# A change to a kernel

A Trainium2 kernel in raw Bass. Each change is traced through the code before it is run; then its result is given, and at the end why.

## The inputs

The reference program's inputs, by name, type and shape:

~~~text
x: float32 [10000, 512]
src: int32 [5000]
dst: int32 [5000]
edge_attr_64: float32 [5000, 64]
L0_gnn_W_e: float32 [64, 512]
L0_gnn_b_e: float32 [512]
L0_gnn_W1: float32 [512, 1024]
L0_gnn_b1: float32 [1024]
L0_gnn_g1: float32 [1024]
L0_gnn_beta1: float32 [1024]
L0_gnn_W2: float32 [1024, 512]
L0_gnn_b2: float32 [512]
L0_gnn_g2: float32 [512]
L0_gnn_beta2: float32 [512]
L0_gnn_eps: float32 []
L0_ffn_controller: float32 [512, 16, 4]
L0_ffn_f1: float32 [512, 16, 4, 32]
L0_ffn_f2: float32 [16, 4, 32, 512]
~~~

## The kernel

This version passes the check below. Parts that the changes do not touch are left out, as marked.

~~~python
import numpy as np
import concourse.bass as bass
from concourse import mybir
from contextlib import ExitStack
F32 = mybir.dt.float32
F32R = mybir.dt.float32r
I32 = mybir.dt.int32
ALU = mybir.AluOpType
ACT = mybir.ActivationFunctionType
AX = mybir.AxisListType
N, H = 10000, 512
E, ED = 5000, 64
P = 128
KH = H // P
F = 2 * H
KF = F // P
EPS = 1e-5
# ... lines 18 to 24 stand in the diff
CW = 500
NCH = N // CW
SUB = 4
RT = CW // SUB
GT = 16
NE, NS, FF = 16, 4, 32
ES = NE * NS
GB = P // GT
TB = 8
BW = TB * P
NB = -(-N // BW)
NT = -(-N // P)
TL = NT - (NB - 1) * TB
F2P = 4
QB = ES // GT
GH = GB // 2
HP = P // 2
XB = 2
def wait_apart(eng, met, *waits):
    found = [(sem, value if isinstance(value, int) else eng.to_reg(value)) for sem, value in waits]
    eng.wait_ge(*met)
    for sem, value in found:
        eng.wait_ge(sem, value)
def edge_aggregate(nc, sem, psum, ident, x, src, dst, edge_attr, W_e, b_e, agg, W1, w1, vectors, vec, w2, first):
    with ExitStack() as ctx:
        def sb(name, shape, dt=F32):
            return ctx.enter_context(nc.sbuf_tensor(name, shape, dt))
        zeros = first["at"][0][:, :, :].rearrange("p j h -> p (j h)")
        web = sb("web", [ED + 1, H])
        before = sb("before", [P, EW * EP])
        trash, mhalf = sb("trash", [P, EW]), sb("mhalf_e", [P, EW])
        scol, dcol = sb("scol", [P, ET], I32), sb("dcol", [P, ET], I32)
        ea = sb("ea", [EP, ET, ED])
        dcolf, cnt = sb("dcolf", [P, ET]), sb("cnt", [P, ET])
# ... lines 59 to 69 stand in the diff
        wld, const = sem("edge_w_loaded"), sem("edge_const")
        zeroed = [sem(f"zeroed{i}") for i in range(ZQ)]
        vld, w1ld, w1h, w1l = sem("vectors_loaded"), sem("w1_loaded"), sem("w1_hi_done"), sem("w1_lo_done")
# ... lines 73 to 91 stand in the diff
                sp.wait_ge(const, 2)
                sp.dma_start(scol[0:EP, :], src.rearrange("(p i) -> p i", i=ET)).then_inc(lds, 16)
                sp.dma_start(dcol[0:EP, :], dst.rearrange("(p i) -> p i", i=ET)).then_inc(ldd, 16)
                attr = edge_attr.rearrange("(p i) d -> p i d", i=ET)
                for p0, p1 in ((0, EP // 16 * 16), (EP // 16 * 16, EP)):
                    sp.dma_start(ea[p0:p1, :, :], attr[p0:p1]).then_inc(lde, 16)
                sp.dma_start(web[0:ED, :], W_e).then_inc(wld, 16)
                sp.dma_start(web[ED:ED + 1, :], b_e.rearrange("(a n) -> a n", a=1)).then_inc(wld, 16)
                sp.wait_ge(zr, 1)
                for i, (c0, c1) in enumerate(pieces):
                    if i >= ZQ:
                        sp.wait_ge(zeroed[i % ZQ], 16 * (i // ZQ))
# ... lines 104 to 109 stand in the diff
                        sp.dma_start(vec[name][:, :], vectors[name].rearrange("(m p) -> p m", p=P)).then_inc(vld, 16)
# ... lines 111 to 116 stand in the diff
                sp.wait_ge(sca, 16 * ET)
                rows = agg[0:CW, :].rearrange("(j p) h -> p j h", p=RT)
                for j in range(SUB):
                    for p0, p1 in ((0, RT // 16 * 16), (RT // 16 * 16, RT)):
                        sp.dma_start(first["at"][0][p0:p1, j, :], rows[p0:p1, j, :]).then_inc(first["ldj"][j], 16)
            @block.scalar
            def _(act):
                def attributes(w):
                    act.wait_ge(tpr, w + 1)
# ... lines 126 to 140 stand in the diff
                    for t in window(w):
                        act.wait_ge(cpr, t + 1)
# ... lines 143 to 154 stand in the diff
                nc.gpsimd.memset(scol[:, :], 0).then_inc(const, 1)
                nc.gpsimd.iota(dcol[:, :].rearrange("p (w i) -> p w i", i=EW), pattern=[[0, EN], [P, EW]], base=N,
# ... lines 157 to 163 stand in the diff
                nc.gpsimd.memset(mhalf[:, :], -0.5).then_inc(const, 1)
                pool.wait_ge(const, 6)
                nc.gpsimd.memset(eaT[ED:ED + 1, :, :], 1.0).then_inc(const, 1)
                pool.wait_ge(const, 7)
                nc.gpsimd.memset(cnt[:, :], 0.0).then_inc(const, 1)
                pool.wait_ge(const, CONST)
                def gather(w):
                    if w >= XW:
                        pool.wait_ge(mhr, EW * (w - XW + 1))
# ... lines 173 to 179 stand in the diff
                    pool.wait_ge(vpe, w + 1)
                    nc.gpsimd.tensor_tensor(rs[0:EP, a:b], ve[0:EP, a:b], mhalf[0:EP, :], ALU.pow).then_inc(rst, 1)
                def scatter(w):
                    pool.wait_ge(ix, w + 1)
                    if w >= 1:
                        pool.wait_ge(sca, 16 * EW * w)
                    for t in window(w):
                        pool.wait_ge(cbr, t + 1)
                        nc.gpsimd.indirect_dma_start(
                            out=agg, out_offset=bass.IndirectOffsetOnAxis(ap=idx[:, t:t + 1], axis=0),
                            in_=comb[:, t % (2 * EW), :], in_offset=None, compute_op=ALU.add).then_inc(sca, 16)
# ... lines 191 to 197 stand in the diff
                for w in range(EN):
# ... lines 199 to 206 stand in the diff
                                                ALU.pow).then_inc(first["rst"], 1)
            @block.vector
            def _(dve):
                nc.vector.memset(zeros[:, :], 0.0).then_inc(zr, 1)
                nc.vector.memset(comb[:, :, :], 0.0).then_inc(zr, 1)
                dve.wait_ge(ldd, 16)
                dve.wait_ge(const, CONST)
                nc.vector.tensor_copy(dcolf[:, :], dcol[:, :]).then_inc(dcf, 1)
                dve.wait_ge(dcf, 1)
                dve.wait_ge(zr, 2)
                def matches(w):
                    a, b = w * EW, (w + 1) * EW
                    dve.wait_ge(drp, w + 1)
                    if w >= 3:
# ... lines 221 to 276 stand in the diff
                for k in range(KH):
                    split_weight(nc.vector, w1["whole"], w1["hi"], w1["lo"], w1h, w1l, k)
                dve.wait_ge(w1l, KH)
                dve.wait_ge(vld, 16 * len(vec))
                nc.vector.tensor_scalar_add(first["ope"][:, :], vec["eps"][:, :], 1.0).then_inc(first["opr"], 1)
                dve.wait_ge(first["opr"], 1)
                chunk_normalize(nc, dve, first, 0, 0)
            @block.tensor
            def _(pe):
                def turn(w):
                    if w >= 1:
                        pe.wait_ge(etr, w)
                    for t in window(w):
                        j = t % EW
                        last = nc.tensor.transpose(tp[0:ED, j * EP:(j + 1) * EP], ea[:, t, :], ident[0:EP, 0:EP])
                    last.then_inc(tpr, 1)
                def spread(w):
                    if w >= 1:
                        pe.wait_ge(sl, EW * w)
                    for t in window(w):
                        j = t % EW
                        last = nc.tensor.transpose(drow[0:EP, j * EP:(j + 1) * EP], dcolf[0:EP, t:t + 1].to_broadcast([EP, EP]),
                                                   ident[0:EP, 0:EP])
                    last.then_inc(drp, 1)
                def embed(w):
                    pe.wait_ge(etr, w + 1)
                    for t in window(w):
                        j = t % EW
                        if t >= EW:
                            pe.wait_ge(prr, t - EW + 1)
                        nc.tensor.matmul(emb[t % EW][0:EP, :], eaT[:, w % 2, j * EP:(j + 1) * EP], web[:, :],
                                         start=True, stop=True).then_inc(emr, 1)
                def add_up(w):
                    pe.wait_ge(mlr, EW * (w + 1))
                    for t in window(w):
                        j = t % EW
                        if t >= 2:
                            pe.wait_ge(cbr, t - 1)
                        for i in range(j, EW):
                            s = (w % 2) * EW + i
                            pick = sel[w % 3][i][0:EP, j * EP:(j + 1) * EP]
                            nc.tensor.matmul(cps[t % 2][0:EP, :], pick, mhi[0:EP, s, :], start=(i == j), stop=False)
                            last = nc.tensor.matmul(cps[t % 2][0:EP, :], pick, mlo[0:EP, s, :], start=False,
                                                    stop=(i == EW - 1))
                        last.then_inc(cpr, 1)
                pe.wait_ge(dcf, 1)
                spread(0)
                pe.wait_ge(lde, 32)
                turn(0)
                pe.wait_ge(wld, 32)
                pe.wait_ge(const, CONST)
                spread(1)
                embed(0)
                for w in range(EN):
                    if w + 2 < EN:
                        spread(w + 2)
                    if w + 1 < EN:
                        turn(w + 1)
                        embed(w + 1)
                    add_up(w)
def chunk_statistics(nc, dve, first, c, b):
    xt, st, mv, ve = first["xt"], first["st"], first["mv"], first["ve"]
    dve.wait_ge(first["ldx"][b], (c - b) * 16 + 32)
    for j in range(SUB):
        nc.vector.bn_stats(st[0:RT, j, :], xt[b][0:RT, j, :]).then_inc(first["bst"], 1)
    for j in range(SUB):
        wait_apart(dve, (first["ldx"][b], 32), (first["bst"], c * SUB + j + 1))
        nc.vector.bn_aggr(mv[0:RT, j, :], st[0:RT, j, :]).then_inc(first["bag"], 1)
    dve.wait_ge(first["bag"], c * SUB + SUB)
    nc.vector.tensor_scalar_add(ve[0:RT, :], mv[0:RT, :, 1], EPS).then_inc(first["vpe"], 1)
def chunk_normalize(nc, dve, first, c, b):
    xt, ht, mv, rs, rse = first["xt"], first["ht"], first["mv"], first["rs"], first["rse"]
    dve.wait_ge(first["rst"], c + 1)
    nc.vector.tensor_scalar(rse[0:RT, :], rs[0:RT, :], first["ope"][0:RT, 0:1], None, ALU.mult).then_inc(first["rsd"], 1)
    dve.wait_ge(first["rsd"], c + 1)
    if not (isinstance(c, int) and c < 1):
        dve.wait_ge(first["tpr"], c * KH)
    for j in range(SUB):
        nc.vector.tensor_scalar(ht[0:RT, j, :], xt[b][0:RT, j, :], mv[0:RT, j, 0:1], rse[0:RT, j:j + 1],
                                ALU.subtract, ALU.mult).then_inc(first["nrm"], 1)
def split_weight(dve, whole, hi, lo, hi_done, lo_done, k):
# ... lines 358 to 360 left out
    nc_v.tensor_tensor(lo[:, k, :], whole[:, k, :], hi[:, k, :].bitcast(F32), ALU.subtract).then_inc(lo_done, 1)
# ... lines 362 to 370 left out
def gnn_up(nc, sem, psum, ident, mhalf, x, agg, w1, vec, h1T, stats1, W2, w2, first, norm):
    with ExitStack() as ctx:
        def sb(name, shape, dt=F32):
            return ctx.enter_context(nc.sbuf_tensor(name, shape, dt))
        whi, wlo = w1["hi"], w1["lo"]
        b1c = vec["b1"]
        xt, ht, ve, rs = first["xt"], first["ht"], first["ve"], first["rs"]
        at = first["at"]
# ... lines 379 to 384 left out
        ldx = first["ldx"]
# ... lines 386 to 388 left out
        vpe, rst, nrm, tpr = first["vpe"], first["rst"], first["nrm"], first["tpr"]
# ... lines 390 to 392 left out
        def span(c):
            return bass.ds(c * CW, CW)
# ... lines 395 to 403 left out
        with nc.Block() as block:
            @block.sync
            def _(sp):
                def load(c, b):
                    if not static(c, 2):
                        sp.wait_ge(hrd, (c - 1) * SUB)
                    for table, to, done in ((x, xt, ldx), (agg, at, lda)):
# ... lines 411 to 436 left out
            def _(pool):
                def root(c, b):
                    pool.wait_ge(vpe, c + 1)
                    nc.gpsimd.tensor_tensor(rs[0:RT, :], ve[0:RT, :], mhalf[0:RT, 0:SUB], ALU.pow).then_inc(rst, 1)
                def body(c, b):
                    root(c, b)
                    if isinstance(c, int) and c <= 2:
# ... lines 444 to 447 left out
                        for k in half:
                            pool.wait_ge(w2h, k + 1)
                            nc.gpsimd.tensor_tensor(w2["lo"][:, k, :], w2["whole"][:, k, :],
                                                    w2["hi"][:, k, :].bitcast(F32), ALU.subtract).then_inc(w2l, 1)
# ... lines 452 to 455 left out
            def _(dve):
                def prepare(c, b):
                    if not static(c, 1):
                        chunk_statistics(nc, dve, first, c, b)
                        chunk_normalize(nc, dve, first, c, b)
                        dve.wait_ge(lda[b], c * 16 if b == 0 else (c - b) * 16 + 32)
                    for j in range(SUB):
                        if static(c, 1):
                            dve.wait_ge(first["ldj"][j], 32)
                        dve.wait_ge(nrm, c * SUB + j + 1)
                        nc.vector.tensor_tensor(ht[0:RT, j, :], ht[0:RT, j, :], at[b][0:RT, j, :], ALU.add).then_inc(hrd, 1)
                def low(c, b):
                    if not static(c, 2):
                        dve.wait_ge(mmr, (c - 1) * KF)
                    for k in range(KH):
                        dve.wait_ge(hir, c * KH + k + 1)
                        nc.vector.tensor_tensor(hlo[b][:, k, :], tb[k][:, 0:CW], hhi[b][:, k, :].bitcast(F32),
                                                ALU.subtract).then_inc(lor, 1)
                def stats(c, b, m0, m1):
                    for m in range(m0, m1):
                        dve.wait_ge(evr, c * KF + m + 1)
                        nc.vector.bn_stats(stats1[:, m, bass.ds(c * 6, 6)], h1o[b][:, m, :]).then_inc(str_, 1)
# ... lines 478 to 491 left out
            def _(act):
                def high(c, b):
                    if not static(c, 2):
                        act.wait_ge(mmr, (c - 1) * KF)
                    for k in range(KH):
                        act.wait_ge(tpr, c * KH + k + 1)
                        nc.scalar.activation(hhi[b][:, k, :], tb[k][:, 0:CW], ACT.Copy).then_inc(hir, 1)
                def evict(c, b, m0, m1):
# ... lines 500 to 505 left out
                    for m in range(m0, m1):
                        act.wait_ge(mmr, c * KF + m + 1)
                        nc.scalar.activation(h1o[b][:, m, :], mb[m % 4][:, 0:CW], ACT.Identity,
                                             bias=b1c[:, m:m + 1]).then_inc(evr, 1)
# ... lines 510 to 519 left out
            def _(pe):
                def turn(c, b):
                    if static(c, 1):
                        for j in range(SUB):
                            pe.wait_ge(hrd, j + 1)
                            for k in range(KH):
                                last = nc.tensor.transpose(tb[k][:, j * RT:(j + 1) * RT],
                                                           ht[0:RT, j, k * P:(k + 1) * P], ident[0:RT, 0:RT])
# ... lines 528 to 532 left out
                    for k in range(KH):
                        for j in range(SUB):
                            last = nc.tensor.transpose(tb[k][:, j * RT:(j + 1) * RT], ht[0:RT, j, k * P:(k + 1) * P],
# ... lines 536 to 571 left out
def norm_root(nc, pool, norm, mhalf):
    pool.wait_ge(norm["vpe"], 1)
    nc.gpsimd.tensor_tensor(norm["rs"][:, :], norm["ve"][:, :], mhalf[:, 0:norm["n"]], ALU.pow).then_inc(norm["rst"], 1)
def norm_finish(nc, dve, norm, gam, bet, n):
    mv, ve, rs, sc, sh = norm["mv"], norm["ve"], norm["rs"], norm["sc"], norm["sh"]
# ... lines 577 to 579 left out
    nc.vector.tensor_tensor(sc[:, :], gam[:, :], rs[:, :], ALU.mult).then_inc(norm["scr"], 1)
    dve.wait_ge(norm["scr"], 1)
    nc.vector.tensor_tensor(rs[:, :], mv[:, :, 0], sc[:, :], ALU.mult).then_inc(norm["tmr"], 1)
    dve.wait_ge(norm["tmr"], 1)
    nc.vector.tensor_tensor(sh[:, :], bet[:, :], rs[:, :], ALU.subtract).then_inc(norm["shr"], 1)
    dve.wait_ge(norm["shr"], 1)
def gnn_down(nc, sem, psum, ident, mhalf, h1T, vec, w2, h2T, stats2, norm, norm2, f1, f1s, wf1, h2first, ldh2):
    with ExitStack() as ctx:
        def sb(name, shape, dt=F32):
            return ctx.enter_context(nc.sbuf_tensor(name, shape, dt))
# ... lines 590 to 603 left out
        def span(c):
            return bass.ds(c * CW, CW)
# ... lines 606 to 615 left out
        with nc.Block() as block:
# ... lines 617 to 649 left out
            def _(dve):
                def low(c, b):
                    if not static(c, 2):
                        dve.wait_ge(mmr, (c - 1) * KH)
                    for k in range(KF):
                        dve.wait_ge(hir, c * KF + k + 1)
                        nc.vector.tensor_tensor(alo[b][:, k, :], aw[:, k, :], ahi[b][:, k, :].bitcast(F32),
                                                ALU.subtract).then_inc(lor, 1)
                def stats(c, b, m0=0, m1=KH):
                    for m in range(m0, m1):
                        dve.wait_ge(evr, c * KH + m + 1)
                        nc.vector.bn_stats(stats2[:, m, bass.ds(c * 6, 6)], h2o[b][:, m, :]).then_inc(str_, 1)
# ... lines 662 to 675 left out
            def _(act):
                act.wait_ge(norm["shr"], 1)
                def nonlinear(c, b):
# ... lines 679 to 682 left out
                    for k in range(KF):
# ... lines 684 to 687 left out
                        nc.scalar.activation(aw[:, k, :], h1[b][:, k, :], ACT.Silu, bias=sh[:, k:k + 1],
                                             scale=sc[:, k:k + 1]).then_inc(awr, 1)
                        act.wait_ge(awr, c * KF + k + 1)
                        nc.scalar.activation(ahi[b][:, k, :], aw[:, k, :], ACT.Copy).then_inc(hir, 1)
                def evict(c, b):
# ... lines 693 to 695 left out
                    for m in range(KH):
                        act.wait_ge(mmr, c * KH + m + 1)
                        nc.scalar.activation(h2o[b][:, m, :], psum[(4 * b + m)][:, 0:CW], ACT.Identity,
                                             bias=b2c[:, m:m + 1]).then_inc(evr, 1)
# ... lines 700 to 722 left out
def mixture(nc, sem, psum, ident, mhalf, x, h2T, x1d, controller, f1s, f2, out, stats2, norm2, wf1, h2first, ldh):
    with ExitStack() as ctx:
        def sb(name, shape, dt=F32):
            return ctx.enter_context(nc.sbuf_tensor(name, shape, dt))
        f2s = sb("f2s", [P, NE, H])
# ... lines 728 to 734 left out
        x1 = [sb(f"x1_{i}", [P, H]) for i in range(XB)]
        st, mv = sb("st2", [P, 6]), sb("mvx", [P, 2])
        ve, rs = sb("vex", [P, 1]), sb("rsx", [P, 1])
        xn = [sb(f"xn2_{i}", [P, H]) for i in range(2)]
        xhi = [sb(f"xn2_hi{i}", [P, H], F32R) for i in range(2)]
        xlo = [sb(f"xn2_lo{i}", [P, H], F32R) for i in range(2)]
# ... lines 741 to 746 left out
        ihi = [sb(f"inter_hi{i}", [P, H], F32R) for i in range(QB)]
        ilo = [sb(f"inter_lo{i}", [P, H], F32R) for i in range(QB)]
        x1b = [sb(f"x1_back{i}", [P, H]) for i in range(2)]
# ... lines 750 to 767 left out
        bst, bag, vpe, rst = sem("x1_stats"), sem("x1_meanvar"), sem("x1_var_eps"), sem("x1_rstd")
# ... lines 769 to 780 left out
        def row(k, j):
            if k * TB + j >= (NB - 1) * TB:
                j += (k - (NB - 1)) * TB
                return N - TL * P + j * P
# ... lines 785 to 962 left out
        with nc.Block() as block:
            @block.sync
            def _(sp):
# ... lines 966 to 968 left out
                def load_h(k, p):
# ... lines 970 to 973 left out
                    sp.dma_start(h2[p % 2][:, :, 0:width], h2T[:, :, bass.ds(row(k, 2 * p), width)].rearrange("m p n -> p m n"))\
                        .then_inc(ldh[p % 2], 16)
                def load_x(k, j):
# ... lines 977 to 979 left out
                    sp.dma_start(x1[t % XB][:, :], x[bass.ds(row(k, j), P), :]).then_inc(ldx[t % XB], 16)
                def store_x1(k, j):
                    t = k * TB + j
                    sp.wait_ge(x1r, t + 1)
                    sp.dma_start(x1d[bass.ds(t * P, P), :], x1[t % XB][:, :]).then_inc(x1s[t % XB], 16)
                def load_back(kb, j):
# ... lines 986 to 991 left out
                    sp.dma_start(x1b[j % 2][:, :], x1d[bass.ds(t * P, P), :]).then_inc(ldb[j % 2], 16)
                def store_out(kb, j):
                    t = kb * TB + j
                    sp.wait_ge(otr, t + 1)
                    sp.dma_start(out[bass.ds(row(kb, j), P), :], x1b[j % 2][:, :]).then_inc(ots[j % 2], 16)
# ... lines 997 to 1022 left out
            def _(pool):
# ... lines 1024 to 1030 left out
                def root(k, j):
                    t = k * TB + j
                    pool.wait_ge(vpe, t + 1)
                    nc.gpsimd.tensor_tensor(rs[:, :], ve[:, :], mhalf[:, 0:1], ALU.pow).then_inc(rst, 1)
                def split(k, j):
# ... lines 1036 to 1040 left out
                    nc.gpsimd.tensor_tensor(xlo[j % 2][:, :], xn[j % 2][:, :], xhi[j % 2][:, :].bitcast(F32),
                                            ALU.subtract).then_inc(xlr, 1)
# ... lines 1043 to 1047 left out
                def body(k, kb):
                    for what, n in schedule(k, kb):
                        if what == "keep":
                            keep(k, n)
                        if what == "stats":
                            root(k, n)
# ... lines 1054 to 1060 left out
            def _(dve):
                def constants_front():
# ... lines 1063 to 1075 left out
                    nc.vector.tensor_scalar(mtg[:, :], gid[:, 0:GH], pqf[:, 0:1], None, ALU.is_equal).then_inc(cstv, 1)
                def constants_back():
                    dve.wait_ge(cstv, CONSTA)
                    nc.vector.tensor_scalar(mrt[:, :], tgid[:, :], pqf[:, 1:2], None, ALU.is_equal).then_inc(cstv, 1)
                    for i in range(2):
                        half = slice(i * ES, (i + 1) * ES)
                        nc.vector.tensor_scalar(rep[half, :], repf[half, :], pqf[half, 2 + i:3 + i], None, ALU.is_equal)\
                            .then_inc(cstv, 1)
                def new_tile(k, j):
# ... lines 1085 to 1087 left out
                    nc.vector.tensor_tensor(x1[t % XB][:, :], x1[t % XB][:, :], bA[:, :], ALU.add).then_inc(x1r, 1)
                def statistics(k, j):
                    t = k * TB + j
                    dve.wait_ge(x1r, t + 1)
                    nc.vector.bn_stats(st[:, :], x1[t % XB][:, :]).then_inc(bst, 1)
                    dve.wait_ge(bst, t + 1)
                    nc.vector.bn_aggr(mv[:, :], st[:, :]).then_inc(bag, 1)
                    dve.wait_ge(bag, t + 1)
                    nc.vector.tensor_scalar_add(ve[:, :], mv[:, 1:2], EPS).then_inc(vpe, 1)
                def normalize(k, j):
                    t = k * TB + j
                    dve.wait_ge(rst, t + 1)
                    if not static(t, 2):
                        dve.wait_ge(t2, t - 1)
                        dve.wait_ge(xlr, t - 1)
                    nc.vector.tensor_scalar(xn[t % 2][:, :], x1[t % XB][:, :], mv[:, 0:1], rs[:, 0:1],
                                            ALU.subtract, ALU.mult).then_inc(xnr, 1)
                def select(k, p):
# ... lines 1106 to 1110 left out
                    nc.vector.tensor_tensor(lg3, bL[0:n, :].rearrange("p (g t) -> p g t", t=GT),
                                            tie[0:n, :].unsqueeze(1).to_broadcast([n, GB, GT]), ALU.add).then_inc(lgr, 1)
# ... lines 1113 to 1118 left out
                    nc.vector.tensor_tensor(pn[q % 2][0:n, :].rearrange("p (g t) -> p g t", t=GT), lg3,
                                            mx[0:n, :].unsqueeze(2).to_broadcast([n, GB, GT]), ALU.is_equal).then_inc(pnr, 1)
                def spread(k, p):
# ... lines 1122 to 1125 left out
                    nc.vector.tensor_tensor(pbd[:, 0:n, :, :].rearrange("p a e g -> p (a e) g"),
                                            bP[:, 0:n * ES].unsqueeze(2).to_broadcast([P, n * ES, GH]),
                                            mtg[:, :].unsqueeze(1).to_broadcast([P, n * ES, GH]), ALU.mult).then_inc(pbr, 1)
                def back_rows(kb, j):
# ... lines 1130 to 1135 left out
                    nc.vector.tensor_tensor(rbd[j % 2][:, :, :], bI[2 + j % 2][:, :].rearrange("p (b t) -> p b t", t=P),
                                            mrt[:, :].unsqueeze(1).to_broadcast([P, QB, P]), ALU.mult).then_inc(rr, 1)
                def inter_low(kb, u):
# ... lines 1139 to 1142 left out
                    nc.vector.tensor_tensor(ilo[b][:, :], bI[b][:, :], ihi[b][:, :].bitcast(F32),
                                            ALU.subtract).then_inc(ilr, 1)
                def result(kb, j):
# ... lines 1146 to 1148 left out
                    nc.vector.tensor_tensor(x1b[j % 2][:, :], bF[:, :], x1b[j % 2][:, :], ALU.add).then_inc(otr, 1)
                def body(k, kb):
                    for what, n in schedule(k, kb):
# ... lines 1152 to 1160 left out
                        if what == "norm":
                            normalize(k, n)
# ... lines 1163 to 1183 left out
            def _(act):
                act.wait_ge(norm2["shr"], 1)
                def nonlinear(k, p, c0, c1):
# ... lines 1187 to 1189 left out
                    for c in range(c0, c1):
                        nc.scalar.activation(h2[p % 2][:, c, 0:width], h2[p % 2][:, c, 0:width], ACT.Silu, bias=sh[:, c:c + 1],
                                             scale=sc[:, c:c + 1]).then_inc(gr, 1)
                def to_yT(k, j, c, r):
                    t = k * TB + j
                    act.wait_ge(yp, t * KH + c + r + 1)
                    nc.scalar.activation(yT[:, c:c + 2, :, j * GB + r * GH:j * GB + (r + 1) * GH],
                                         bY[c // 2][r][:, :].rearrange("p (c e g) -> p c e g", c=2, g=GH), ACT.Copy).then_inc(yr, 1)
                def body(k, kb):
                    for what, n in schedule(k, kb):
# ... lines 1200 to 1208 left out
                        if what == "unit":
# ... lines 1210 to 1213 left out
                            nc.scalar.activation(ihi[b][:, :], bI[b][:, :], ACT.Copy).then_inc(ihr, 1)
                        if what == "turn_x":
# ... lines 1216 to 1219 left out
                            nc.scalar.activation(xT[:, n % 2, :, :], bB[:, :].rearrange("p (k n) -> p k n", n=P),
                                                 ACT.Copy).then_inc(xTr, 1)
                        if what == "inner":
# ... lines 1223 to 1225 left out
                            for s in range(1, NS, 2):
                                relu(nc.scalar.activation, n[1], s, ACT.Relu).then_inc(ina, 1)
# ... lines 1228 to 1380 left out
def gnn_mixture(nc, x, src, dst, edge_attr, W_e, b_e, W1, b1, g1, beta1, W2, b2, g2, beta2, eps,
                controller, f1, f2, out):
    agg = nc.dram_tensor("aggregate", [N + TRASH, H], F32, kind="Internal").ap()
    h1T = nc.dram_tensor("h1T", [KF, P, N], F32, kind="Internal").ap()
    h2T = nc.dram_tensor("h2T", [KH, P, N], F32, kind="Internal").ap()
    x1d = nc.dram_tensor("x1", [NB * BW, H], F32, kind="Internal").ap()
    with ExitStack() as ctx:
# ... lines 1388 to 1391 left out
        def sem(name):
            return ctx.enter_context(nc.semaphore(name))
# ... lines 1394 to 1397 left out
        with nc.Block() as block:
            @block.gpsimd
            def _(pool):
                nc.gpsimd.memset(ident[:, :], 0.0).then_inc(identity, 1)
                pool.wait_ge(identity, 1)
                nc.gpsimd.affine_select(out=ident[:, :], in_=ident[:, :], compare_op=ALU.not_equal, fill=1.0,
# ... lines 1404 to 1413 left out
        def norm_buffers(ctx, name, n):
            part = {"n": n, "mv": ctx.enter_context(nc.sbuf_tensor(f"{name}_mv", [P, n, 2], F32))}
            for what in ("ve", "rs", "sc", "sh"):
                part[what] = ctx.enter_context(nc.sbuf_tensor(f"{name}_{what}", [P, n], F32))
            part["agr"], part["vpe"], part["rst"] = sem(f"{name}_agg"), sem(f"{name}_var_eps"), sem(f"{name}_rstd")
            part["scr"], part["tmr"], part["shr"] = sem(f"{name}_scale"), sem(f"{name}_mean_scaled"), sem(f"{name}_shift")
            return part
        def first_buffers(ctx, wide):
            def sb(name, shape):
                return ctx.enter_context(nc.sbuf_tensor(name, shape, F32))
            xt0, ht, xt1, at1 = [wide[:, i, :].rearrange("p (j h) -> p j h", j=SUB) for i in range(4)]
            part = {"xt": [xt0, xt1], "at": [sb("at0", [P, SUB, H]), at1], "ht": ht,
                    "comb": wide[:, 2:4, :].rearrange("p a (t h) -> p (a t) h", h=H), "st": sb("st", [P, SUB, 6]), "mv": sb("mv", [P, SUB, 2]),
                    "ope": sb("one_plus_eps", [P, 1])}
            for what in ("ve", "rs", "rse"):
# ... lines 1429 to 1431 left out
            part["bst"], part["bag"], part["vpe"] = sem("xstats"), sem("xmeanvar"), sem("xvar_eps")
# ... lines 1433 to 1440 left out
        with nc.sbuf_tensor("stats1", [P, KF, NCH * 6], F32) as stats1, ExitStack() as second:
            norm1 = norm_buffers(second, "norm1", KF)
            w2 = split_buffers(second, "w2", KF, H)
            with ExitStack() as first:
                w1 = split_buffers(first, "w1", KH, F)
                whole = first.enter_context(nc.sbuf_tensor("weight_whole", [P, KH * F], F32))
                w1["whole"] = whole[:, :].rearrange("p (k n) -> p k n", k=KH)
                w2["whole"] = whole[:, :].rearrange("p (k n) -> p k n", k=KF)
                chunk = first_buffers(first, f1s)
                edge_aggregate(nc, sem, psum, ident, x, src, dst, edge_attr, W_e, b_e, agg, W1, w1, vectors, vec, w2, chunk)
                gnn_up(nc, sem, psum, ident, mhalf, x, agg, w1, vec, h1T, stats1, W2, w2, chunk, norm1)
# ... lines 1452 to 1456 left out
def kernel(**inputs):
# ... lines 1458 to 1467 left out
    args.append(nc.dram_tensor("out_0", (N, H), F32, kind="ExternalOutput").ap())
# ... lines 1469 to 1471 left out
~~~

## The check

Each version is built for the chip and then run in the instruction-level simulator with its race detector on. The run must end, and the outputs must be finite and agree with the reference within bounds. A version can fail by a data race, a semaphore race, a deadlock, NaN or inf, wrong values, a read of memory that it has not written, or a refusal by the build. The simulator fills memory that was never written with NaN and refuses most reads of bytes that still belong to an earlier tile.

## Change 1, to the kernel above

~~~diff
--- before.py
+++ after.py
@@ -18,7 +18,7 @@
 EP, ET = 125, 40
 EW = 4
 EN = ET // EW
-XW = 4
+XW = 6
 ZQ = 3
 ZC = 2048
 TRASH = EW * P
@@ -59,11 +59,11 @@
         away, gone = sb("away", [P, ET]), sb("gone", [P, ET])
         idx = sb("idx", [P, ET], I32)
         eaT = sb("eaT", [ED + 1, 2, EW * EP])
-        xg = sb("xg", [P, XW * EW, H])
+        xg = sb("xg", [P, (XW - 2) * EW, H])
+        groups = [xg[:, w * EW:(w + 1) * EW, :] for w in range(XW - 2)] + [first["xt"][0], first["ht"]]
         st, mv = sb("est", [P, ET, 6]), sb("emv", [P, ET, 2])
         ve, rs, nb = sb("eve", [P, ET]), sb("ers", [P, ET]), sb("enb", [P, ET])
         sel = [[sb(f"sel{i}_{j}", [P, (j + 1) * EP], F32R) for j in range(EW)] for i in range(3)]
-        scr = [sb(f"scr{j}", [P, (j + 1) * EP]) for j in range(EW)]
         comb = first["comb"]
         mhi, mlo = w2["hi"], w2["lo"]
         tp, drow, emb, cps = psum[0], psum[1], psum[2:6], psum[6:8]
@@ -73,19 +73,20 @@
         lds, ldd, lde = sem("src_loaded"), sem("dst_loaded"), sem("attr_loaded")
         gat = [sem(f"rows_gathered{i}") for i in range(XW)]
         sca = sem("rows_added")
-        zr, dcf, drp, sl, ct = sem("zeros_ready"), sem("dstf"), sem("dst_row_psum"), sem("sel_ready"), sem("cnt_ready")
+        zr, dcf, drp, sl = sem("zeros_ready"), sem("dstf"), sem("dst_row_psum"), sem("sel_ready")
         aw, gn, ix = sem("away_ready"), sem("gone_ready"), sem("idx_ready")
+        nmr = sem("normalized")
         bst, bag, vpe, rst, nbr = sem("estats"), sem("emeanvar"), sem("evar_eps"), sem("erstd"), sem("emean_rstd")
-        prr, msr, mhr, mlr = sem("pre_ready"), sem("msg_ready"), sem("msg_hi_ready"), sem("msg_lo_ready")
+        prr, mhr, mlr = sem("pre_ready"), sem("msg_hi_ready"), sem("msg_lo_ready")
         tpr, etr, emr, cpr, cbr = sem("ea_transposed"), sem("eaT_ready"), sem("emb_ready"), sem("comb_psum"), sem("comb_ready")
         CONST = 8
-        flat = agg.rearrange("a b -> (a b)").rearrange("(p c) -> p c", p=P)
+        flat = agg[0:N, :].rearrange("a b -> (a b)").rearrange("(p c) -> p c", p=P)
         cols = flat.shape[1]
         pieces = [(c, min(c + ZC, cols)) for c in range(0, cols, ZC)]
         def window(w):
             return range(w * EW, (w + 1) * EW)
-        def slot(t):
-            return t % (XW * EW)
+        def rows_of(t):
+            return groups[t // EW % XW][:, t % EW, :]
         with nc.Block() as block:
             @block.sync
             def _(sp):
@@ -104,6 +105,7 @@
                     sp.dma_start(flat[:, c0:c1], zeros[:, 0:c1 - c0]).then_inc(zeroed[i % ZQ], 16)
                 for i in range(ZQ):
                     sp.wait_ge(zeroed[i], 16 * len(pieces[i::ZQ]))
+                sp.wait_ge(sca, 16 * EW * 3)
                 sp.dma_start(w1["whole"][:, :, :], W1.rearrange("(k p) n -> p k n", p=P)).then_inc(w1ld, 16)
                 with nc.allow_non_contiguous_dma(reason="vectors by channel"):
                     for name in ("b1", "g1", "beta1", "b2", "g2", "beta2"):
@@ -111,6 +113,7 @@
                 sp.dma_start(vec["eps"][:, :], vectors["eps"].rearrange("(a n) -> a n", a=1).to_broadcast([P, 1]))\
                     .then_inc(vld, 16)
                 rows = x[0:CW, :].rearrange("(j p) h -> p j h", p=RT)
+                sp.wait_ge(mlr, EW * (XW - 1))
                 for p0, p1 in ((0, RT // 16 * 16), (RT // 16 * 16, RT)):
                     sp.dma_start(first["xt"][0][p0:p1, :, :], rows[p0:p1]).then_inc(first["ldx"][0], 16)
                 sp.wait_ge(vld, 16 * len(vec))
@@ -126,15 +129,17 @@
                     if w >= 2:
                         act.wait_ge(emr, EW * (w - 1))
                     nc.scalar.activation(eaT[0:ED, w % 2, :], tp[0:ED, 0:EW * EP], ACT.Copy).then_inc(etr, 1)
+                def normalize(w):
+                    act.wait_ge(nbr, w + 1)
+                    for t in window(w):
+                        nc.scalar.activation(rows_of(t)[0:EP, :], rows_of(t)[0:EP, :], ACT.Identity, bias=nb[0:EP, t:t + 1],
+                                             scale=rs[0:EP, t:t + 1]).then_inc(nmr, 1)
                 def messages(w):
                     for t in window(w):
-                        s = slot(t)
                         act.wait_ge(prr, t + 1)
-                        nc.scalar.activation(xg[0:EP, s, :], xg[0:EP, s, :], ACT.Relu, bias=nb[0:EP, t:t + 1]).then_inc(msr, 1)
-                        act.wait_ge(msr, t + 1)
                         if w >= 2:
                             act.wait_ge(cpr, EW * (w - 1))
-                        nc.scalar.activation(mhi[0:EP, t % (2 * EW), :], xg[0:EP, s, :], ACT.Copy).then_inc(mhr, 1)
+                        nc.scalar.activation(mhi[0:EP, t % (2 * EW), :], rows_of(t)[0:EP, :], ACT.Relu).then_inc(mhr, 1)
                 def collect(w):
                     if w >= 2:
                         act.wait_ge(sca, 16 * EW * (w - 1))
@@ -143,12 +148,18 @@
                         nc.scalar.activation(comb[0:EP, t % (2 * EW), :], cps[t % 2][0:EP, :], ACT.Copy).then_inc(cbr, 1)
                 act.wait_ge(const, CONST)
                 attributes(0)
+                normalize(0)
                 for w in range(EN):
-                    if w >= 1:
+                    late = w >= EN - 2
+                    if w >= 1 and not late:
                         collect(w - 1)
                     if w + 1 < EN:
                         attributes(w + 1)
                     messages(w)
+                    if late:
+                        collect(w - 1)
+                    if w + 1 < EN:
+                        normalize(w + 1)
                 collect(EN - 1)
             @block.gpsimd
             def _(pool):
@@ -157,7 +168,7 @@
                                channel_multiplier=1).then_inc(const, 1)
                 nc.gpsimd.memset(before[:, :], 1.0).then_inc(const, 1)
                 pool.wait_ge(const, 3)
-                nc.gpsimd.affine_select(out=before[:, :], in_=before[:, :], compare_op=ALU.is_gt, fill=0.0,
+                nc.gpsimd.affine_select(out=before[:, :], in_=before[:, :], compare_op=ALU.is_ge, fill=0.0,
                                         base=(EW - 1) * EP, pattern=[[-1, EW * EP]], channel_multiplier=1).then_inc(const, 1)
                 nc.gpsimd.iota(trash[:, :], pattern=[[P, EW]], base=N, channel_multiplier=1,
                                allow_small_or_imprecise_dtypes=True).then_inc(const, 1)
@@ -173,7 +184,7 @@
                         pool.wait_ge(mlr, EW * (w - XW + 1))
                     for t in window(w):
                         nc.gpsimd.indirect_dma_start(
-                            out=xg[:, slot(t), :], out_offset=None, in_=x, in_offset=bass.IndirectOffsetOnAxis(
+                            out=rows_of(t), out_offset=None, in_=x, in_offset=bass.IndirectOffsetOnAxis(
                                 ap=scol[:, t:t + 1], axis=0)).then_inc(gat[w % XW], 16)
                 def root(w):
                     a, b = w * EW, (w + 1) * EW
@@ -191,7 +202,7 @@
                 pool.wait_ge(lds, 16)
                 for w in range(XW):
                     gather(w)
-                for w in range(XW - 1):
+                for w in range(4):
                     root(w)
                 for i in range(ZQ):
                     pool.wait_ge(zeroed[i], 16 * len(pieces[i::ZQ]))
@@ -199,8 +210,8 @@
                     scatter(w)
                     if w + XW < EN:
                         gather(w + XW)
-                    if w + XW - 1 < EN:
-                        root(w + XW - 1)
+                    if w >= 1 and w + 3 < EN:
+                        root(w + 3)
                     if w == EN - 2:
                         pool.wait_ge(first["vpe"], 1)
                         nc.gpsimd.tensor_tensor(first["rs"][0:RT, :], first["ve"][0:RT, :], mhalf[0:RT, 0:SUB],
@@ -221,56 +232,57 @@
                         dve.wait_ge(cpr, EW * (w - 2))
                     for t in window(w):
                         i = t % EW
-                        nc.vector.tensor_scalar(sel[w % 3][i][0:EP, :], drow[0:EP, 0:(i + 1) * EP],
-                                                dcolf[0:EP, t:t + 1], None, ALU.is_equal).then_inc(sl, 1)
+                        nc.vector.scalar_tensor_tensor(
+                            out=sel[w % 3][i][0:EP, :], in0=drow[0:EP, 0:(i + 1) * EP], scalar=dcolf[0:EP, t:t + 1],
+                            in1=before[0:EP, (EW - 1 - i) * EP:EW * EP], op0=ALU.is_equal, op1=ALU.mult,
+                            accum_out=cnt[0:EP, t:t + 1]).then_inc(sl, 1)
                     nc.vector.tensor_tensor(away[:, a:b], trash[:, :], dcolf[:, a:b], ALU.subtract).then_inc(aw, 1)
-                    for t in window(w):
-                        i = t % EW
-                        dve.wait_ge(sl, t + 1)
-                        nc.vector.tensor_tensor_reduce(out=scr[i][0:EP, :], in0=sel[w % 3][i][0:EP, :].bitcast(F32),
-                                                       in1=before[0:EP, (EW - 1 - i) * EP:EW * EP], scale=1.0, scalar=0.0,
-                                                       op0=ALU.mult, op1=ALU.max, accum_out=cnt[0:EP, t:t + 1]).then_inc(ct, 1)
                     dve.wait_ge(aw, w + 1)
-                    dve.wait_ge(ct, b)
-                    nc.vector.tensor_tensor(gone[:, a:b], away[:, a:b], cnt[:, a:b], ALU.mult).then_inc(gn, 1)
+                    dve.wait_ge(sl, b)
+                    nc.vector.scalar_tensor_tensor(out=gone[:, a:b], in0=cnt[:, a:b], scalar=1.5, in1=away[:, a:b],
+                                                   op0=ALU.is_gt, op1=ALU.mult).then_inc(gn, 1)
                     dve.wait_ge(gn, w + 1)
                     nc.vector.tensor_tensor(idx[:, a:b], gone[:, a:b], dcolf[:, a:b], ALU.add).then_inc(ix, 1)
                 def statistics(w):
                     a, b = w * EW, (w + 1) * EW
                     dve.wait_ge(gat[w % XW], 16 * EW * (w // XW + 1))
                     for t in window(w):
-                        nc.vector.bn_stats(st[0:EP, t, :], xg[0:EP, slot(t), :]).then_inc(bst, 1)
+                        nc.vector.bn_stats(st[0:EP, t, :], rows_of(t)[0:EP, :]).then_inc(bst, 1)
                     for t in window(w):
                         dve.wait_ge(bst, t + 1)
                         nc.vector.bn_aggr(mv[0:EP, t, :], st[0:EP, t, :]).then_inc(bag, 1)
                     dve.wait_ge(bag, b)
                     nc.vector.tensor_scalar_add(ve[0:EP, a:b], mv[0:EP, a:b, 1], EPS).then_inc(vpe, 1)
-                def combine(w):
+                def bias(w):
                     a, b = w * EW, (w + 1) * EW
                     dve.wait_ge(rst, w + 1)
                     nc.vector.scalar_tensor_tensor(out=nb[0:EP, a:b], in0=mv[0:EP, a:b, 0], scalar=-1.0, in1=rs[0:EP, a:b],
                                                    op0=ALU.mult, op1=ALU.mult).then_inc(nbr, 1)
-                    dve.wait_ge(nbr, w + 1)
+                def combine(w):
                     for t in window(w):
                         dve.wait_ge(emr, t + 1)
-                        nc.vector.scalar_tensor_tensor(out=xg[0:EP, slot(t), :], in0=xg[0:EP, slot(t), :],
-                                                       scalar=rs[0:EP, t:t + 1], in1=emb[t % EW][0:EP, :],
-                                                       op0=ALU.mult, op1=ALU.add).then_inc(prr, 1)
+                        dve.wait_ge(nmr, t + 1)
+                        nc.vector.tensor_tensor(rows_of(t)[0:EP, :], rows_of(t)[0:EP, :], emb[t % EW][0:EP, :], ALU.add)\
+                            .then_inc(prr, 1)
                     if w >= 2:
                         dve.wait_ge(cpr, EW * (w - 1))
                     for t in window(w):
                         dve.wait_ge(mhr, t + 1)
-                        nc.vector.tensor_tensor(mlo[0:EP, t % (2 * EW), :], xg[0:EP, slot(t), :],
-                                                mhi[0:EP, t % (2 * EW), :].bitcast(F32), ALU.subtract).then_inc(mlr, 1)
+                        nc.vector.scalar_tensor_tensor(out=mlo[0:EP, t % (2 * EW), :], in0=rows_of(t)[0:EP, :], scalar=0.0,
+                                                       in1=mhi[0:EP, t % (2 * EW), :].bitcast(F32), op0=ALU.max,
+                                                       op1=ALU.subtract).then_inc(mlr, 1)
                 matches(0)
                 matches(1)
                 statistics(0)
+                bias(0)
                 statistics(1)
+                bias(1)
                 for w in range(EN):
                     combine(w)
                     if w + 2 < EN:
                         statistics(w + 2)
                         matches(w + 2)
+                        bias(w + 2)
                     if w == EN - 2:
                         chunk_statistics(nc, dve, first, 0, 0)
                 dve.wait_ge(w1ld, 16)
~~~

### Trace

1. The hunks in order.
 - Constants: XW 4 to 6.
 - Buffers: `xg` holds XW-2 = 4 groups. `groups` adds `first["xt"][0]` and `first["ht"]`. `scr` is gone.
 - Semaphores: `ct` and `msr` are gone, `nmr` is new. `flat` covers only agg rows 0..N. `slot` becomes `rows_of`.
 - Sync: waits on `sca` 192 before W1 and on `mlr` 20 before the xt load.
 - Scalar: new `normalize`. Relu now writes `mhi` directly. `collect(w - 1)` is moved for w >= 8.
 - Pool: `before` uses is_ge, gathers go to `rows_of`, the root schedule changes.
 - Vector: `matches` uses a fused op with accum_out into `cnt`. `bias` is split from `combine`. `mlo` uses max then subtract.

2. Groups. EN = 40/4 = 10. Windows 0..3 and 6..9 use xg groups 0..3, window 4 uses xt0, window 5 uses ht. In `wide`, xt0 is index 0 and ht index 1, while `comb` is `wide[:, 2:4, :]`, so they are disjoint. `zeros` is at0, a separate tensor. xg keeps 16 tiles as before, and removing `scr` only frees space.

3. Does the chunk load of xt0 overwrite window 4? `sp.wait_ge(mlr, EW * (XW - 1))` is 20, which is the completed `mlo` of t = 16..19. Each of those followed a wait on `mhr`, so the Scalar reader is covered too. ht is rewritten by `chunk_normalize` only after the loop. By then `matches(9)` has waited for cpr 28, and add_up(5) needed mlr 24. Both reuses are ordered.

4. Gather semaphores. gather(6) waits for mlr 4 and writes group 0. gat[0] then goes from 64 to 128, and `statistics(6)` waits for 64*(6//6+1) = 128. statistics(0) waited for 64 before mlr could reach 4, so window 6 cannot fill the first wait. The new sca wait of 192 is exact, since scatter(3) itself waits for 16*4*3 = 192 before it issues.

5. Selection arithmetic. `before` is 1 where col <= 375 + p. With the slice starting at (3-i)*125, the local column satisfies l <= 125*i + p. `sel` therefore pairs an edge with itself and earlier edges of its window. In `add_up`, output (j, q) sums matching edges at or after it, so the first occurrence receives the whole sum. cnt is 1 for the first and at least 2 for later ones, provided accum_out sums. The threshold 1.5 sends the later ones to trash. Whether accum_out of this op is a sum is not stated by the Trainium skill. Operands are PSUM `drow`, SBUF `before` and a pointer scalar, with one tensor from PSUM, which is legal under the skill's PSUM page.

6. Trash rows. `flat = agg[0:N, :]...` has 40000 columns, in 20 pieces, so rows N..N+511 are not zeroed. Partitions 125..127 keep dcol from the iota with base N and cnt 0, so idx points into trash in every scatter. `compute_op=ALU.add` reads its destination before writing, as the skill's DMA page says. These scatters therefore read DRAM that no printed line writes. The values would stay in rows outside 0..N, so the output need not be affected. Whether the simulator objects to such an accumulate is not shown. This remains a possible fault, of kind G or E.

7. Data flow of the new math. `normalize` computes x*rs + nb in place after `nbr`. nbr follows rst, which follows vpe, and vpe follows the bn_stats reads. `combine` waits for `emr` and `nmr`, adds the PSUM embedding, then increments prr. `mhi` is Relu of that, and `mlo` is max(rows, 0) - mhi after `mhr`. The removed `msr` ordered an in-place Relu that no longer exists. Nothing is lost there.

8. First trips for deadlock. Pool root(3) waits for vpe 4, from statistics(3) in Vector trip 1. That trip needs messages(1), whose Scalar trip needs collect(0), and collect(0) needs no sca. add_up(0) needs mlr 4. Nothing in this chain needs a scatter, so Pool proceeds. In a middle trip, w = 5, bias(7) needs root(7) at Pool index 4. That comes after scatter(4), which needs collect(4), the first call of Scalar trip 5. It moves.

9. The late trips. For w = 8, `late = w >= EN - 2` is true, so Scalar runs attributes(9), messages(8), then collect(7). Does anything before collect(7) depend on it? attributes(9) begins with `act.wait_ge(tpr, w + 1)`, that is tpr >= 10. tpr rises once per `turn`. The Tensor code does turn(0), then turn(w+1) in trip w. After trip 7 it has done turn(0)..turn(8), so tpr = 9. The tenth comes from turn(9) in trip 8, behind add_up(7) of trip 7.

10. Can add_up(7) finish? It covers t = 28..31. `if t >= 2: pe.wait_ge(cbr, t - 1)` asks for 27, 28, 29 and 30. cbr is incremented only in `collect`. Scalar has finished collect(0)..collect(6), since trip 7 is not late, so cbr = 28. t = 28 and 29 pass. t = 30 needs cbr 29, the first copy of collect(7). Scalar is held in attributes(9) on tpr 10, which the Tensor queue reaches only after t = 30. That is a closed cycle: Tensor waits for cbr 29, Scalar waits for tpr 10.

11. Could another order break it? Both waits sit on in-order instruction streams, and neither semaphore has another incrementer. In the old order collect(7) came before attributes(9), which supplied cbr 29 to 32. For w = 9 attributes is absent, so the move would be harmless there; w = 8 is the trip that fails. Vector would also stall behind it: combine(8) can finish its adds, but mhr 33 needs messages(8).

12. Weighing. The cycle is certain on every schedule. The unzeroed trash read happens earlier in time, but its being refused is only possible. The forecast is a hang in the edge phase at window 8, with the trash rows as the alternative.

Verdict before the run: it deadlocks (chance of passing: 3 in 100).

### Result

The version deadlocked.

~~~text
DeadlockException: Deadlock detected!
simulate(): machine quiescent with 33 timeline(s) still parked — deadlock:
  core 0 I-1253: parked on SemWait { wait: SyncWait { sync_type: semaphore, id: 163, ant_name: Some("msg_hi_ready"), wait_mode: sem_ge_imm, wait_value: Some(33), wait_reg: None }, receive_overhead_ns: 7 }
  core 0 I-141: parked on SemWait { wait: SyncWait { sync_type: semaphore, id: 148, ant_name: Some("rows_added"), wait_mode: sem_ge_imm, wait_value: Some(640), wait_reg: None }, receive_overhead_ns: 0 }
  core 0 I-1691: parked on SemWait { wait: SyncWait { sync_type: semaphore, id: 169, ant_name: Some("comb_ready"), wait_mode: sem_ge_imm, wait_value: Some(29), wait_reg: None }, receive_overhead_ns: 29 }
[cut]
~~~

## Trying a fix

Steps 9 and 10 found it: I-1691 waits for `comb_ready` 29, which `collect(7)` supplies, and I-1253 for `msg_hi_ready` 33, from `messages(8)`. Both sit behind `attributes(9)`. I-141's `rows_added` 640 is downstream; the list is cut. `collect(7)` must precede `attributes(9)`, while `messages(8)` may stay first.

~~~diff
--- before.py
+++ after.py
@@ -154,9 +154,11 @@
                     if w >= 1 and not late:
                         collect(w - 1)
-                    if w + 1 < EN:
+                    if w + 1 < EN and not late:
                         attributes(w + 1)
                     messages(w)
                     if late:
                         collect(w - 1)
+                        if w + 1 < EN:
+                            attributes(w + 1)
                     if w + 1 < EN:
                         normalize(w + 1)
~~~

`messages(8)` needs `embed(8)`, which Tensor issues before `add_up(7)`, and `normalize(8)` from trip 7. `collect(7)` then frees `add_up(7)`, so `turn(9)` can feed `attributes(9)`. In trip 9, `embed(9)` precedes `add_up(8)`, so `messages(9)` may precede `collect(8)`. Waits and buffers stay unchanged. The accumulator's meaning and the unzeroed trash rows remain risks the hang may have hidden, though seven scatter windows could already run. Chance of passing: 86 in 100.

The patched version passed the check.

The run confirms that the moved call ends the hang and that no further fault stops the check; the patched version was not run on a chip. The patch cures the fault and keeps `messages(w)` ahead of `collect(w - 1)` in both late trips. It gives up issuing attributes(9) ahead of messages(8). Setting `late = w >= EN - 1` would be another place, giving up the late order at w = 8.

## Why change 1 failed

The deciding rule comes from the code: two engines' in-order streams must not each hold, behind a wait, the increment that the other waits for. Before the change `collect(w - 1)` stood ahead of `attributes(w + 1)` in every trip from w = 1, so Tensor could finish add_up and reach the next `turn`. A chip would hang too (not run).

The trace in hindsight. The forecast of a hang at window 8 was right, and steps 9 and 10 decided it. Step 11's Vector stall is also in the message. Step 5 left the meaning of `accum_out` open, and step 6 left open the scatter-adds into trash rows that no printed line writes. The patched version keeps both, so the check accepts both; the simulator pass settles neither for a chip.

To carry over. When a change moves one call behind another on an engine's queue, list what the call now in front waits for and check, at each trip that the move touches, whether the engines that supply those increments can reach them without the call that was delayed.
